# Two-layer graph network: graph attention, then masked multi-head attention, with layer norms

A Trainium2 kernel in raw Bass, and a series of changes to it. Each change is traced through the code, then its result is given.

Each engine has its own program that walks the 8 batches in turns, which PE, ACT and DVE divide into 32 slots, numbered 12 to 43, and counting semaphores tie the programs together. A turn overlaps three batches: layer 0 of batch `b + 2` (stage A), the normalised rows and projections of batch `b + 1` (stage B), and the layer 1 attention and output of batch `b`. PE computes products into PSUM, ACT and DVE evacuate and normalise them, Pool masks `p0` and forms low parts, residuals and powers, and SP moves data. The operands `p` and `v` of the second attention product are split into a high and a low part, and extra columns of ones in `vaug` give the softmax denominators. Guard values are collected on the way, and a slower general path runs when the flag in `general` is not zero.

## The inputs

The reference program's inputs, by name, type and shape:

~~~text
x: float32 [8, 1024, 128]
adj: int32 [1024, 1024]
L0_gnn_W: float32 [128, 128]
L0_gnn_a: float32 [256, 1]
L1_gnn_wq: float32 [128, 128]
L1_gnn_bq: float32 [128]
L1_gnn_wk: float32 [128, 128]
L1_gnn_bk: float32 [128]
L1_gnn_wv: float32 [128, 128]
L1_gnn_bv: float32 [128]
L1_gnn_wo: float32 [128, 128]
L1_gnn_bo: float32 [128]
~~~

## The kernel

This version passes the check below. Parts that the changes do not touch are left out, as marked.

~~~python
import concourse.bass as bass
from concourse import mybir
from contextlib import ExitStack
F32 = mybir.dt.float32
BF16 = mybir.dt.bfloat16
F8 = mybir.dt.float8e4
F32R = mybir.dt.float32r
I32 = mybir.dt.int32
ACT = mybir.ActivationFunctionType
ALU = mybir.AluOpType
AX = mybir.AxisListType
B, N, F = 8, 1024, 128
H, D = 4, 32
P = 128
T = N // P
HALF = 512
NH = N // HALF
U = H * T
SQ = 32
EPS = 1e-5
SLOPE = 0.2
MASKED = -1e30
TURN = 12
B1_AT = TURN + U - 2 * T
S_BUF, P_BUF = 2, 3
GROUP = 4
G = U // GROUP
H_JOBS = [(0, 3), (3, 6), (6, 8)]
A_JOBS = 2 + len(H_JOBS) + NH + 1
LN_LINKS = 5
S12_LIMIT = 32.0
SUM_LIMIT = 2.0 ** -60
class Chain:
    def __init__(self, engine, sem, start):
        self.engine, self.sem, self.at = engine, sem, start
    def __call__(self, instruction):
        instruction.then_inc(self.sem, 1)
        self.at = self.at + 1
        self.engine.wait_ge(self.sem, self.at)
class Steps:
    def __init__(self, names):
        self.before, self.total = {}, 0
        for name in names.split():
            name, _, dmas = name.partition("*")
            self.before[name] = self.total
            self.total += 16 * int(dmas) if dmas else 1
PREP0 = Steps("x_in*1 xT xT_out h h_out s2 s2_out")
NORM = " stats aggr eps pow norm store*1"
TILE0 = Steps("in*2 xT xT_out s1 s1_out z lrelu bias e max neg exp pT pT_out agg rec y" + NORM)
PREP1 = Steps("x_in*1 xT xT_out k k_out v v_out")
HEAD = Steps("s e max some neg exp pT pT_out agg least rec rec_some o")
TILE1 = Steps("in*2 xT xT_out q q_out bias " + " ".join(f"head{h}_{n}" for h in range(H) for n in HEAD.before)
              + " oT oT_out proj y bo" + NORM)
BATCH_STEPS = PREP0.total + T * TILE0.total + PREP1.total + T * TILE1.total
def build(nc, x, adj, W, a, wq, bq, wk, bk, wv, bv, wo, bo, ident_in, out):
    ctx = ExitStack()
    with ctx:
        def sb(name, shape, dt):
            return ctx.enter_context(nc.sbuf_tensor(name, shape, dt))
        def sem(name):
            return ctx.enter_context(nc.semaphore(name))
# ... lines 62 to 94 left out
        k_st = sb("k_st", [P, H, N], F32R)
        v_nat = sb("v_nat", [P, T, F], F32)
        vaug = sb("vaug", [P, H, T, P], F32R)
        work = sb("work", [P, 4, N], F32)
        pr = work[:, 0:2, :]
# ... lines 100 to 102 left out
        p_lo = sb("p_lo", [P, P_BUF, N], F32R)
        den_sq = sb("den_sq", [P, N // SQ], F32)
        rec_sq = sb("rec_sq", [P, N // SQ], F32)
        den_all = sb("den_all", [P, 2], F32)
        num = sb("num", [P, N], F32)
        w_nat = num[:, 0:5 * P].rearrange("p (i c) -> p i c", c=P)
        oT = sb("oT", [P, N], F32)
        x1res = sb("x1res", [P, T, F], F32)
        y1 = sb("y1", [P, T, F], F32)
        y1_flat = y1[:, :, :].rearrange("p t c -> p (t c)")
        stats = sb("stats", [P, 2, T, 6], F32)
        lnw = sb("lnw", [P, 2, 6, T], F32)
        pool_wait = sb("pool_wait", [P, T], F32)
        half_neg = sb("half_neg", [P, T], F32)
        s12_max = sb("s12_max", [P, T, 2], F32)
        den_min = sb("den_min", [P, 1], F32)
        poison = sb("poison", [P, T], F32)
        safe = sb("safe", [P, 4], F32)
        general = sb("general", [1, 1], I32)
        col = sb("col", [P, 8], F32)
        ps_s = [ctx.enter_context(nc.psum_tensor(f"ps_s{i}", [P, N], F32)) for i in range(2)]
        ps_o = [ctx.enter_context(nc.psum_tensor(f"ps_o{i}", [P, HALF], F32)) for i in range(2)]
        ps_ac = ctx.enter_context(nc.psum_tensor("ps_ac", [P, HALF], F32))
        ps_b = ctx.enter_context(nc.psum_tensor("ps_b", [P, HALF], F32))
        loaded = sem("loaded")
# ... lines 128 to 179 left out
        def unit(b, k):
            return b * U + k + 1
        def y1_count(b, j=0):
            return 1 + 2 * b + j
        def tile0(b, t):
            return 1 + b * BATCH_STEPS + PREP0.total + t * TILE0.total
        def prep1(b):
            return tile0(b, T)
        def tile1(b, t):
            return prep1(b) + PREP1.total + t * TILE1.total
        @block.sync
        def _(sync):
# ... lines 192 to 202 left out
            for t in range(T):
                nc.sync.dma_start(adj_in[:, t, :], adj_v[:, t, :]).then_inc(adj_loaded[t], 16)
            def held(count):
                return count if isinstance(count, int) else sync.snap(count)
            def load_x(b):
                rows = x_v[held(b)]
                sync.wait_ge(x_lonely, held(T * b))
                nc.sync.dma_start(xnat[:, :, :], rows).then_inc(x_loaded, 16)
            def stack(b, h, wait_scores=True):
                rows = slice(h * D, (h + 1) * D)
                parts, used = held(2 * NH * (b + 1)), held(unit(b - 1, T * (h + 1) - 1))
                if h == 0:
                    sync.wait_ge(qk_lo, parts)
                if wait_scores:
                    sync.wait_ge(s_ready, used)
                for r in range(4):
                    at = slice(r * D, (r + 1) * D)
                    nc.sync.dma_start(q_st[at, h, :].bitcast(F32), qk[rows, r % 2, :].bitcast(F32)).then_inc(stacked[h], 16)
                    nc.sync.dma_start(k_st[at, h, :].bitcast(F32), qk[rows, 2 + r // 2, :].bitcast(F32)).then_inc(stacked[h], 16)
            def store(b):
                rows, ready = out_v[held(b)], held(b + 1)
                sync.wait_ge(out_ready, ready)
                nc.sync.dma_start(rows, y1[:, :, :]).then_inc(out_stored, 16)
            def body(b, more_x, more_b):
                if more_b:
                    for h in range(H):
                        stack(b + 1, h)
                if more_x:
                    load_x(b + 3)
                store(b)
            def general_path():
                adj_t = adj.rearrange("(p t) m -> p t m", t=T)
                with sync.Fori(0, B) as b:
                    xb, ob = x_v[b], out_v[b]
                    sync.wait_ge(turn, 1 + b * BATCH_STEPS)
                    nc.sync.dma_start(xnat[:, :, :], xb).then_inc(turn, 16)
                    with sync.Fori(0, T) as t:
# ... lines 240 to 242 left out
                        sync.wait_ge(turn, tile0(b, t) + TILE0.before["store"])
                        nc.sync.dma_start(out_v[b, :, t, :], g_y).then_inc(turn, 16)
                    sync.wait_ge(turn, prep1(b))
                    nc.sync.dma_start(xnat[:, :, :], ob).then_inc(turn, 16)
                    with sync.Fori(0, T) as t:
                        sync.wait_ge(turn, tile1(b, t))
                        nc.sync.dma_start(g_adj, adj_t[:, t, :]).then_inc(turn, 16)
                        nc.sync.dma_start(g_x, out_v[b, :, t, :]).then_inc(turn, 16)
                        sync.wait_ge(turn, tile1(b, t) + TILE1.before["store"])
                        nc.sync.dma_start(out_v[b, :, t, :], g_y).then_inc(turn, 16)
                sync.wait_ge(turn, 1 + B * BATCH_STEPS)
            load_x(1)
# ... lines 255 to 268 left out
        def _(pe):
            mm, tr = nc.tensor.matmul, nc.tensor.transpose
            def setup():
                pe.wait_ge(loaded, 16 * 11)
                for i in range(4):
                    tr(ps_b[:, i * P:(i + 1) * P], w_nat[:, i, :], ident[:, :])
                last = tr(ps_ac[:, 0:P], w_nat[:, 4, :], ident[:, :])
                last.then_inc(set_pe, 1)
                pe.wait_ge(set_act, 2)
                mm(ps_ac[:, 0:2], w_t[:, 0, :], a12[:, :], start=True, stop=True).then_inc(set_pe, 1)
# ... lines 279 to 298 left out
            def a_start(b, j, c_before):
                if j:
                    pe.wait_ge(a_evac, A_JOBS * b + j)
                elif c_before is not None:
                    pe.wait_ge(y1_evac, y1_count(c_before))
# ... lines 304 to 316 left out
            def a_s1(b, c):
                a_start(b, 2 + len(H_JOBS) + c, None)
                for i in range(4):
                    last = tr(ps_ac[:, i * P:(i + 1) * P], s12[:, 4 * c + i, 0:1].to_broadcast([P, P]), ident[:, :])
                last.then_inc(a_job, 1)
            def a_mean(b):
                a_start(b, A_JOBS - 1, None)
                pe.wait_ge(hsum_ready, b + 1)
                mm(ps_ac[:, 0:F], mean_of[:, :], hsum[:, :], start=True, stop=True).then_inc(a_job, 1)
            def b1_half(b, i, bank_free):
# ... lines 327 to 329 left out
                if i == 0:
                    pe.wait_ge(p0_ready, T * (b + 1))
                    if bank_free is not None:
                        pe.wait_ge(v_evac, bank_free)
                elif nt == lo and half == 0:
                    pe.wait_ge(y0_evac, len(H_JOBS) * b + j)
                for t in range(half * T // 2, (half + 1) * T // 2):
                    last = mm(ps_b[:, (nt - lo) * (F + 1):(nt - lo + 1) * (F + 1)], p0[:, t, nt * P:(nt + 1) * P],
                              haug[:, t, :], start=t == 0, stop=t == T - 1)
                if nt == hi - 1 and half == 1:
                    last.then_inc(y0_job, 1)
            def b_x1T(b, j, y0_free):
                if j == 0:
                    pe.wait_ge(x1_ready, b + 1)
                    pe.wait_ge(y0_evac, y0_free)
                else:
                    pe.wait_ge(x1T_evac, 2 * b + j)
                for i in range(4):
                    last = tr(ps_b[:, i * P:(i + 1) * P], x1[:, 4 * j + i, :], ident[:, :])
                last.then_inc(b_job, 1)
            def b_qk(b, j):
                if j == 0:
                    pe.wait_ge(x1T_evac, 2 * (b + 1))
                else:
                    pe.wait_ge(qk_lo, 4 * b + j)
                mm(ps_b[:, :], w_t[:, 1 + j // NH, :], x1T[:, (j % NH) * HALF:(j % NH + 1) * HALF],
                   start=True, stop=True).then_inc(b_job, 1)
            def b_v(b, j):
                if j == 0:
                    pe.wait_ge(qk_lo, 4 * (b + 1))
                else:
                    pe.wait_ge(v_evac, 2 * b + j)
                for i in range(4):
                    t = 4 * j + i
                    last = mm(ps_b[:, i * P:(i + 1) * P], x1T[:, t * P:(t + 1) * P], w_t[:, 3, :],
                              start=True, stop=True)
                last.then_inc(b_job, 1)
# ... lines 367 to 380 left out
            def values(b, k):
                h, pair, g = k // T, k % GROUP, k // GROUP
                if k % T == 0:
                    pe.wait_ge(v_ready, H * b + h + 1)
                if pair == 0 and not (isinstance(b, int) and b == 0 and g < 2):
                    pe.wait_ge(o_evac, G * b + g - 1)
                pe.wait_ge(p_ready, unit(b, k))
                for i in range(2):
                    for part in (p_hi, p_lo):
                        last = mm(ps_o[g % 2][:, :], vaug[:, h, 2 * pair + i, :],
                                  part[:, k % P_BUF, i * HALF:(i + 1) * HALF],
                                  start=pair == 0 and i == 0 and part is p_hi,
                                  stop=pair == GROUP - 1 and i == 1 and part is p_lo)
                last.then_inc(pv_done, 1)
            def c_project(b, j, a_before):
                if j == 0:
                    pe.wait_ge(oT_ready, b + 1)
                    pe.wait_ge(a_evac, a_before)
                else:
                    pe.wait_ge(y1_evac, y1_count(b, j))
                for i in range(4):
                    t = 4 * j + i
                    last = mm(ps_ac[:, i * P:(i + 1) * P], oT[:, t * P:(t + 1) * P], w_t[:, 4, :],
                              start=True, stop=True)
                last.then_inc(c_job, 1)
            def body(b, now, stage_a, stage_b, after):
                first = isinstance(b, int) and b < 0
                for s in range(TURN, TURN + U):
                    k = s + 2
                    if now and k < U:
                        scores(b, k)
                    elif after and k >= U:
                        scores(b + 1, k - U)
                    if stage_a:
                        if s in (12, 13):
                            a_transpose(b + 2, s - 12, None if first else b)
                        if s in (14, 15, 16):
                            a_h(b + 2, s - 14)
                        if s in (18, 19):
                            a_s1(b + 2, s - 18)
                        if s == 20:
                            a_mean(b + 2)
                        if s >= B1_AT:
                            b1_half(b + 2, s - B1_AT, 2 * (b + 2))
                    if stage_b:
                        if s in (17, 18):
                            b_x1T(b + 1, s - 17, len(H_JOBS) * (b + 2))
                        if 19 <= s < 23:
                            b_qk(b + 1, s - 19)
                        if s in (23, 24):
                            b_v(b + 1, s - 23)
                    if now and s in (36, 38):
                        c_project(b, (s - 36) // 2, A_JOBS * (b + 3) if stage_a else A_JOBS * B)
                    if now and s < U:
                        values(b, s)
                    elif after and s >= U:
                        values(b + 1, s - U)
            setup()
            pe.wait_ge(set_dve, 2)
            for j in range(2):
                a_transpose(0, j, None)
            for j in range(len(H_JOBS)):
                a_h(0, j)
            for c in range(NH):
                a_s1(0, c)
# ... lines 446 to 457 left out
            def g_x_prep(steps, base):
                pe.wait_ge(turn, base + steps.before["xT"])
                for t in range(T):
                    last = tr(ps_s[0][:, t * P:(t + 1) * P], xnat[:, t, :], ident[:, :])
                last.then_inc(turn, 1)
            def g_tile_start(steps, base):
                pe.wait_ge(turn, base + steps.before["xT"])
                tr(ps_b[:, 0:P], g_x, ident[:, :]).then_inc(turn, 1)
# ... lines 466 to 529 left out
        def _(act):
            def setup():
                act.wait_ge(set_pe, 1)
                nc.scalar.copy(w_t[:, 0:4, :], ps_b[:, :].rearrange("p (i o) -> p i o", o=P)).then_inc(set_act, 1)
                nc.scalar.copy(w_t[:, 4, :], ps_ac[:, 0:P]).then_inc(set_act, 1)
# ... lines 535 to 539 left out
            def a_xT(b, j):
                act.wait_ge(a_job, A_JOBS * b + j + 1)
                nc.scalar.copy(xT[:, j * HALF:(j + 1) * HALF], ps_ac[:, :]).then_inc(a_evac, 1)
            def a_h(b, j):
                lo, hi = H_JOBS[j]
                act.wait_ge(a_job, A_JOBS * b + 2 + j + 1)
                if j == 0 and not (isinstance(b, int) and b == 0):
                    act.wait_ge(hsum_ready, b)
                    act.wait_ge(s12_chain, 2 * b)
                src = ps_ac[:, 0:(hi - lo) * (F + 2)].rearrange("p (t c) -> p t c", c=F + 2)
                nc.scalar.copy(haug[:, lo:hi, 0:F], src[:, :, 0:F])
                nc.scalar.copy(s12[:, lo:hi, :], src[:, :, F:F + 2]).then_inc(a_evac, 1)
            def a_exp(b):
                act.wait_ge(a_evac, A_JOBS * b + 2 + len(H_JOBS))
                if not (isinstance(b, int) and b == 0):
                    act.wait_ge(p0_raw, T * b)
                nc.scalar.activation(e_s2[:, :], s12[:, :, 1], ACT.Exp)
                nc.scalar.activation(e_s2s[:, :], s12[:, :, 1], ACT.Exp, scale=SLOPE).then_inc(e_ready, 1)
            def a_s1(b, c):
                act.wait_ge(a_job, A_JOBS * b + 2 + len(H_JOBS) + c + 1)
                nc.scalar.activation(e_s1[:, c * HALF:(c + 1) * HALF], ps_ac[:, :], ACT.Exp,
                                     scale=1.0 - SLOPE).then_inc(a_evac, 1)
            def a_mean(b):
                act.wait_ge(a_job, A_JOBS * (b + 1))
                nc.scalar.copy(hmean[:, :], ps_ac[:, 0:F]).then_inc(a_evac, 1)
            def b_x1T(b, j):
                act.wait_ge(b_job, 8 * b + j + 1)
                nc.scalar.copy(x1T[:, j * HALF:(j + 1) * HALF], ps_b[:, :]).then_inc(x1T_evac, 1)
            def b_qk(b, j):
                act.wait_ge(b_job, 8 * b + 2 + j + 1)
                if j == 0 and not (isinstance(b, int) and b == 0):
                    for h in range(H):
                        act.wait_ge(stacked[h], 16 * 8 * b)
                nc.scalar.activation(qk[:, 2 * (j // NH), (j % NH) * HALF:(j % NH + 1) * HALF], ps_b[:, :],
                                     ACT.Identity, bias=(bq_col, bk_col)[j // NH][:, :]).then_inc(qk_hi, 1)
            def b_v(b, h):
                act.wait_ge(v_evac, 2 * (b + 1))
                if not (isinstance(b, int) and b == 0):
                    act.wait_ge(pv_done, unit(b - 1, T * (h + 1) - 1))
                nc.scalar.copy(vaug[:, h, :, 0:D], v_nat[:, :, h * D:(h + 1) * D]).then_inc(v_hi, 1)
            def exp_unit(b, k):
                start = isinstance(b, int) and b == 0
# ... lines 582 to 585 left out
                if not (start and k < P_BUF):
                    act.wait_ge(pv_done, unit(b, k - (P_BUF if k >= U % P_BUF else U % P_BUF)))
                nc.scalar.activation(p_hi[:, k % P_BUF, :], ps_s[k % S_BUF][:, :], ACT.Exp,
                                     scale=float(D) ** -0.5).then_inc(p_hi_ready, 1)
            def group_out(b, g):
                h, c = g // NH, g % NH
                rows, cols = slice(h % 2 * 2 * D, (h % 2 + 1) * 2 * D), slice(c * HALF, (c + 1) * HALF)
                act.wait_ge(pv_done, unit(b, GROUP * (g + 1) - 1))
                if g % 4 == 0 and not (isinstance(b, int) and b == 0):
                    act.wait_ge(den_used, 2 * b - 1 + h // 2)
                nc.scalar.copy(low_den[rows, h // 2, cols], ps_o[g % 2][2 * D:4 * D, :]).then_inc(o_den, 1)
            def body(b, now, stage_a, stage_b, after):
                for s in range(TURN, TURN + U):
                    k = s + 1
                    if now and k < U:
                        exp_unit(b, k)
                    elif after and k >= U:
                        exp_unit(b + 1, k - U)
                    if s % GROUP == 0:
                        g = s // GROUP - 1
                        if now and g < G:
                            group_out(b, g)
                        elif after and g >= G:
                            group_out(b + 1, g - G)
                    if stage_a:
                        if s in (12, 13):
                            a_xT(b + 2, s - 12)
                        if s in (14, 15, 16):
                            a_h(b + 2, s - 14)
                        if s == 17:
                            a_exp(b + 2)
                        if s in (18, 19):
                            a_s1(b + 2, s - 18)
                        if s == 20:
                            a_mean(b + 2)
                    if stage_b:
                        if s in (17, 18):
                            b_x1T(b + 1, s - 17)
                        if 19 <= s < 23:
                            b_qk(b + 1, s - 19)
                        if s in (25, 26, 27):
                            b_v(b + 1, s - 25)
                        if s == 34:
                            b_v(b + 1, 3)
# ... lines 630 to 643 left out
            body(B - 1, True, False, False, False)
            def g_step(steps, base, name, dst, src, **bias):
                act.wait_ge(turn, base + steps.before[name])
                if bias:
                    nc.scalar.activation(dst, src, ACT.Identity, **bias).then_inc(turn, 1)
                else:
                    nc.scalar.copy(dst, src).then_inc(turn, 1)
            def g_exp(steps, base, name, scale):
                act.wait_ge(turn, base + steps.before[name + "exp"])
# ... lines 653 to 681 left out
        def _(dve):
            v = nc.vector
            def setup():
                v.memset(ones16[:, :], 1.0)
                v.memset(mean_of[:, :], 1.0 / N)
                v.memset(half_neg[:, :], -0.5)
                v.memset(s12_max[:, :, :], 0.0)
                v.memset(den_min[:, :], 1.0).then_inc(y1_evac, 1)
                v.memset(poison[:, :], 0.0).then_inc(out_stored, 1)
                v.memset(haug[:, :, F:F + 1], 1.0)
                v.memset(vaug[:, :, :, :].bitcast(F32), 1.0)
                dve.wait_ge(loaded, 16 * 11)
                v.tensor_copy(w_aug[:, 0:F], w_nat[:, 0, :])
                v.tensor_scalar(masked_diag[:, :], ident[:, :], -MASKED, None, ALU.mult)
                v.tensor_copy(ident16[:, :], ident[:, :]).then_inc(set_dve, 1)
                dve.wait_ge(set_pe, 2)
                v.tensor_copy(w_aug[:, F:F + 2], ps_ac[:, 0:2]).then_inc(set_dve, 1)
            def setup_adj():
                for t in range(T):
                    dve.wait_ge(adj_loaded[t], 16)
                    v.tensor_scalar(adj01[:, t, :], adj_in[:, t, :], 0.0, None, ALU.not_equal).then_inc(set_dve, 1)
# ... lines 703 to 715 left out
            def a_hsum(b):
                dve.wait_ge(a_evac, A_JOBS * b + 2 + len(H_JOBS))
                v.tensor_reduce(hsum[:, :], haug[:, :, 0:F].rearrange("p t c -> p c t"), AX.X,
                                ALU.add).then_inc(hsum_ready, 1)
            def a_guard(b):
                link = Chain(dve, s12_chain, 2 * b)
                link(v.tensor_tensor(s12_max[:, :, :], s12_max[:, :, :], s12[:, :, :], ALU.max))
                link(v.scalar_tensor_tensor(out=s12_max[:, :, :], in0=s12[:, :, :], scalar=-1.0,
                                            in1=s12_max[:, :, :], op0=ALU.mult, op1=ALU.max))
            def a_weights(b, t):
                if t == 0:
                    dve.wait_ge(a_evac, A_JOBS * (b + 1))
                    dve.wait_ge(e_ready, b + 1)
                v.tensor_scalar(p0[:, t, :], e_s1[:, :], e_s2[:, t:t + 1], e_s2s[:, t:t + 1],
                                ALU.mult, ALU.max).then_inc(p0_raw, 1)
            def a_lonely(b, t):
                v.scalar_tensor_tensor(out=y0[:, t, :], in0=hmean[:, :], scalar=lonely[:, t:t + 1],
                                       in1=xnat[:, t, :], op0=ALU.mult, op1=ALU.add).then_inc(x_lonely, 1)
            def y0_rows(b, j):
                lo, hi = H_JOBS[j]
                sums = ps_b[:, 0:(hi - lo) * (F + 1)].rearrange("p (t c) -> p t c", c=F + 1)
                dve.wait_ge(y0_job, len(H_JOBS) * b + j + 1)
                link = Chain(dve, rec_chain, 2 * (len(H_JOBS) * b + j))
                link(v.tensor_tensor(rec0[:, lo:hi], sums[:, :, F], lonely[:, lo:hi], ALU.add))
                link(v.reciprocal(rec0[:, lo:hi], rec0[:, lo:hi]))
                dve.wait_ge(x_lonely, T * b + hi)
                for i, t in enumerate(range(lo, hi)):
                    last = v.scalar_tensor_tensor(out=y0[:, t, :], in0=sums[:, i, 0:F], scalar=rec0[:, t:t + 1],
                                                  in1=y0[:, t, :], op0=ALU.mult, op1=ALU.add)
                last.then_inc(y0_evac, 1)
                dve.wait_ge(y0_evac, len(H_JOBS) * b + j + 1)
                for t in range(lo, hi):
                    last = v.bn_stats(stats[:, 0, t, :], y0[:, t, :])
                last.then_inc(stats_ready[0], 1)
            def ln_variance(b, layer):
                link = Chain(dve, ln_chain[layer], LN_LINKS * b)
                dve.wait_ge(stats_ready[layer], (len(H_JOBS), 2)[layer] * (b + 1))
                even, odd = stats[:, layer, :, 0:3], stats[:, layer, :, 3:6]
                w = lnw[:, layer]
                v.tensor_tensor(w[:, 0, :], even[:, :, 1], odd[:, :, 1], ALU.add)
                v.tensor_tensor(w[:, 2, :], even[:, :, 2], odd[:, :, 2], ALU.add)
                link(v.tensor_tensor(w[:, 1, :], even[:, :, 1], odd[:, :, 1], ALU.subtract))
                link(v.scalar_tensor_tensor(out=w[:, 3, :], in0=w[:, 1, :], scalar=0.25, in1=w[:, 1, :],
                                            op0=ALU.mult, op1=ALU.mult))
                link(v.tensor_scalar(w[:, 3, :], w[:, 3, :], EPS, None, ALU.add))
                link(v.tensor_scalar(w[:, 0, :], w[:, 0, :], 0.5, None, ALU.mult))
                v.scalar_tensor_tensor(out=w[:, 4, :], in0=w[:, 2, :], scalar=1.0 / F, in1=w[:, 3, :],
                                       op0=ALU.mult, op1=ALU.add).then_inc(var_ready[layer], 1)
                dve.wait_ge(var_ready[layer], b + 1)
                link(v.scalar_tensor_tensor(out=poison[:, :], in0=w[:, 4, :], scalar=0.0, in1=poison[:, :],
                                            op0=ALU.mult, op1=ALU.add))
            def ln_apply(b, layer, src, dst):
                dve.wait_ge(rstd_ready[layer], b + 1)
                w = lnw[:, layer]
                for t in range(T):
                    last = v.tensor_scalar(dst[:, t, :], src[:, t, :], w[:, 0, t:t + 1], w[:, 5, t:t + 1],
                                           ALU.subtract, ALU.mult)
                return last
            def x1_rows(b):
                if not (isinstance(b, int) and b == 0):
                    dve.wait_ge(x1res_ready, b)
                ln_apply(b, 0, y0, x1).then_inc(x1_ready, 1)
            def qk_low(b, j):
                col = slice((j % NH) * HALF, (j % NH + 1) * HALF)
                dve.wait_ge(qk_hi, 4 * b + j + 1)
                if j == 0 and not (isinstance(b, int) and b == 0):
                    for h in range(H):
                        dve.wait_ge(stacked[h], 16 * 8 * b)
                v.scalar_tensor_tensor(out=qk[:, 2 * (j // NH) + 1, col], in0=ps_b[:, :],
                                       scalar=(bq_col, bk_col)[j // NH][:, :], in1=qk[:, 2 * (j // NH), col],
                                       op0=ALU.add, op1=ALU.subtract).then_inc(qk_lo, 1)
            def v_rows(b, j):
                dve.wait_ge(b_job, 8 * b + 6 + j + 1)
                if j == 0 and not (isinstance(b, int) and b == 0):
                    dve.wait_ge(v_ready, H * b)
                v.tensor_tensor(v_nat[:, 4 * j:4 * j + 4, :], ps_b[:, :].rearrange("p (t c) -> p t c", c=F),
                                bv_bc[:, :].unsqueeze(1).to_broadcast([P, 4, F]), ALU.add).then_inc(v_evac, 1)
            def low_part(b, k):
                dve.wait_ge(p_hi_ready, unit(b, k))
                v.tensor_tensor(p_lo[:, k % P_BUF, :], pr[:, k % 2, :], p_hi[:, k % P_BUF, :],
                                ALU.subtract).then_inc(p_ready, 1)
            def group_out(b, g):
                rows, cols = slice(g // NH * D, (g // NH + 1) * D), slice(g % NH * HALF, (g % NH + 1) * HALF)
                h = g // NH
                dve.wait_ge(o_den, G * b + g + 1)
                v.tensor_tensor(num[rows, cols], ps_o[g % 2][0:D, :], low_den[h % 2 * 2 * D:(h % 2 * 2 + 1) * D, h // 2, cols],
                                ALU.add).then_inc(o_evac, 1)
            def den_squares(b, i):
                link = Chain(dve, den_used, 2 * b + i)
                dve.wait_ge(o_den, G * b + G // 2 * (i + 1))
                v.memset(den_all[:, :], 0.0)
                link(v.transpose(oT[:, :], low_den[:, i, :]))
                for h in range(2 * i, 2 * i + 2):
                    rows = slice((h % 2 * 2 + 1) * D, (h % 2 * 2 + 2) * D)
                    last = v.tensor_tensor(den_sq[h * D:(h + 1) * D, :], oT[rows, 0:N:SQ], lonely_sq[rows, :], ALU.add)
                last.then_inc(den_sq_ready, 1)
            def den_reciprocals(b):
                link = Chain(dve, o_chain, 2 * b)
                dve.wait_ge(den_sq_ready, 2 * (b + 1))
                v.tensor_reduce(den_all[:, 0:1], den_sq[:, :], AX.X, ALU.min)
                v.tensor_reduce(den_all[:, 1:2], den_sq[:, :], AX.X, ALU.add)
                link(v.reciprocal(rec_sq[:, :], den_sq[:, :]))
                v.tensor_tensor(den_min[:, :], den_min[:, :], den_all[:, 0:1], ALU.min)
                v.scalar_tensor_tensor(out=poison[:, 0:1], in0=den_all[:, 1:2], scalar=0.0,
                                       in1=poison[:, 0:1], op0=ALU.mult, op1=ALU.add)
                link(v.transpose(oT[:, :], rec_sq[:, :].unsqueeze(2).to_broadcast([P, N // SQ, SQ])))
            def batch_out(b):
                dve.wait_ge(o_evac, G * (b + 1))
                v.tensor_tensor(oT[:, :], num[:, :], oT[:, :], ALU.mult).then_inc(oT_ready, 1)
            def y1_rows(b, j):
                dve.wait_ge(c_job, 2 * b + j + 1)
                if j == 0:
                    dve.wait_ge(x1res_ready, b + 1)
                    dve.wait_ge(out_stored, 1 + 16 * b)
                ts = slice(4 * j, 4 * j + 4)
                v.tensor_tensor(y1[:, ts, :], ps_ac[:, :].rearrange("p (t c) -> p t c", c=F), x1res[:, ts, :],
                                ALU.add).then_inc(y1_evac, 1)
                dve.wait_ge(y1_evac, y1_count(b, j + 1))
                for t in range(4 * j, 4 * j + 4):
                    last = v.bn_stats(stats[:, 1, t, :], y1[:, t, :])
                last.then_inc(stats_ready[1], 1)
            def body(b, now, stage_a, stage_b, after):
                for s in range(TURN, TURN + U):
                    if now and s < U:
                        low_part(b, s)
                    elif after and s >= U:
                        low_part(b + 1, s - U)
                    if s % GROUP == 1:
                        g = s // GROUP - 1
                        if now and g < G:
                            group_out(b, g)
                        elif after and g >= G:
                            group_out(b + 1, g - G)
                    if stage_b:
                        if s == 12:
                            ln_variance(b + 1, 0)
                        if s == 14:
                            x1_rows(b + 1)
                        if 19 <= s < 23:
                            qk_low(b + 1, s - 19)
                        if s in (23, 24):
                            v_rows(b + 1, s - 23)
                    if stage_a:
                        if s == 17:
                            a_hsum(b + 2)
                        if s == 18:
                            a_guard(b + 2)
                        if 20 <= s < 28:
                            a_weights(b + 2, s - 20)
                        if 22 <= s < 30:
                            a_lonely(b + 2, s - 22)
                        for j, (_, hi) in enumerate(H_JOBS):
                            if s == B1_AT + 2 * hi - 1:
                                y0_rows(b + 2, j)
                    if now:
                        if s == 25:
                            den_squares(b, 0)
                        if s == 33:
                            den_squares(b, 1)
                            den_reciprocals(b)
                        if s == 34:
                            batch_out(b)
                        if s == 36:
                            y1_rows(b, 0)
                        if s == 38:
                            y1_rows(b, 1)
                            ln_variance(b, 1)
                        if s == 40:
                            ln_apply(b, 1, y1, y1).then_inc(out_ready, 1)
            setup()
            setup_adj()
            a_hsum(0)
            a_guard(0)
            setup_masks()
            setup_degrees()
            for t in range(T):
                a_weights(0, t)
            for t in range(T):
                a_lonely(0, t)
            for j in range(len(H_JOBS)):
                y0_rows(0, j)
# ... lines 897 to 912 left out
            def in_tiles(row):
                return row.rearrange("p (q t) -> p t q", t=T)
            def by_tile(row):
                return row.rearrange("p (t q) -> p t q", t=T)
            def g_step(steps, base, name):
                dve.wait_ge(turn, base + steps.before[name])
            def g_norm(steps, base):
# ... lines 920 to 926 left out
                g_step(steps, base, "norm")
                v.tensor_scalar(g_y, g_y, col[:, 5:6], col[:, 7:8], ALU.subtract, ALU.mult).then_inc(turn, 1)
            def g_max(steps, base, name, scale):
                g_step(steps, base, name + "max")
# ... lines 931 to 935 left out
                if name:
                    v.scalar_tensor_tensor(out=col[:, 1:2], in0=col[:, 0:1], scalar=-scale, in1=col[:, 3:4],
                                           op0=ALU.mult, op1=ALU.mult).then_inc(turn, 1)
                else:
                    v.tensor_scalar(col[:, 1:2], col[:, 0:1], -scale, None, ALU.mult).then_inc(turn, 1)
            def g_layer0_tile(b, t):
                base = tile0(b, t)
# ... lines 943 to 947 left out
                g_step(TILE0, base, "bias")
                v.tensor_scalar(by_tile(g_bias), in_tiles(g_adj), 1.0, 1e9, ALU.subtract, ALU.mult).then_inc(turn, 1)
                g_step(TILE0, base, "e")
                v.tensor_tensor(g_e, g_z, g_bias, ALU.add).then_inc(turn, 1)
# ... lines 952 to 955 left out
                v.scalar_tensor_tensor(out=g_y, in0=ps_b[:, 0:F], scalar=col[:, 2:3], in1=g_x,
                                       op0=ALU.mult, op1=ALU.add).then_inc(turn, 1)
                g_norm(TILE0, base)
            def g_layer1_tile(b, t):
                base = tile1(b, t)
                g_step(TILE1, base, "bias")
                v.tensor_scalar(by_tile(g_bias), in_tiles(g_adj), 0.0, MASKED, ALU.is_equal, ALU.mult).then_inc(turn, 1)
                for h in range(H):
                    name = f"head{h}_"
# ... lines 965 to 971 left out
                    g_step(TILE1, base, name + "rec_some")
                    v.tensor_tensor(col[:, 2:3], col[:, 2:3], col[:, 3:4], ALU.mult).then_inc(turn, 1)
                    g_step(TILE1, base, name + "o")
                    v.tensor_scalar(g_o[:, h * D:(h + 1) * D], ps_b[:, 0:D], col[:, 2:3], None,
                                    ALU.mult).then_inc(turn, 1)
                g_step(TILE1, base, "y")
                v.tensor_tensor(g_y, ps_b[:, 0:F], g_x, ALU.add).then_inc(turn, 1)
# ... lines 979 to 981 left out
            def general_path():
                dve.wait_ge(out_stored, 1 + 16 * B)
                v.tensor_scalar(g_wa2, ones16[:, :], w_aug[:, F + 1:F + 2], None, ALU.mult).then_inc(end_chain, 1)
                dve.wait_ge(end_chain, 5)
                with dve.Fori(0, B) as b:
# ... lines 987 to 989 left out
                    v.tensor_tensor(g_v[:, :, :], ps_s[0][:, :].rearrange("p (t c) -> p t c", c=F),
                                    bv_bc[:, :].unsqueeze(1).to_broadcast([P, T, F]), ALU.add).then_inc(turn, 1)
                    with dve.Fori(0, T) as t:
                        g_layer1_tile(b, t)
            dve.wait_ge(turn, 1)
            unsafe = dve.value_load(general[0:1, 0:1])
            with dve.If(unsafe != 0):
                general_path()
        @block.gpsimd
        def _(pool):
            def weights(b, t):
                pool.wait_ge(p0_raw, T * b + t + 1)
                nc.gpsimd.memset(pool_wait[:, t:t + 1], 0.0)
                nc.gpsimd.tensor_tensor(p0[:, t, :], p0[:, t, :], mask01[:, t, :],
                                        ALU.mult).then_inc(p0_ready, 1)
            def rstd(b, layer):
                pool.wait_ge(var_ready[layer], b + 1)
                nc.gpsimd.tensor_tensor(lnw[:, layer, 5, :], lnw[:, layer, 4, :], half_neg[:, :],
                                        ALU.pow).then_inc(rstd_ready[layer], 1)
            def residual(b):
                pool.wait_ge(x1_ready, b + 1)
                if not (isinstance(b, int) and b == 0):
                    pool.wait_ge(y1_evac, y1_count(b))
                nc.gpsimd.tensor_tensor(x1res[:, :, :], x1[:, :, :],
                                        bo_bc[:, :].unsqueeze(1).to_broadcast([P, T, F]),
                                        ALU.add).then_inc(x1res_ready, 1)
            def v_low(b, h):
                pool.wait_ge(v_hi, H * b + h + 1)
                nc.gpsimd.tensor_tensor(vaug[:, h, :, 2 * D:3 * D], v_nat[:, :, h * D:(h + 1) * D],
                                        vaug[:, h, :, 0:D].bitcast(F32), ALU.subtract).then_inc(v_ready, 1)
            def body(b, now, stage_a, stage_b):
                if stage_b:
                    rstd(b + 1, 0)
                if stage_a:
                    for t in range(T):
                        weights(b + 2, t)
                if stage_b:
                    for h in range(H):
                        v_low(b + 1, h)
                if now:
                    rstd(b, 1)
                if stage_b:
                    residual(b + 1)
            for t in range(T):
                weights(0, t)
            body(-1, False, True, True)
            with pool.Fori(0, B - 2) as b:
                body(b, True, True, True)
            body(B - 2, True, False, True)
            body(B - 1, True, False, False)
            def g_pow(steps, base):
                pool.wait_ge(turn, base + steps.before["pow"])
                nc.gpsimd.tensor_tensor(col[:, 7:8], col[:, 7:8], half_neg[:, 0:1], ALU.pow).then_inc(turn, 1)
            def general_path():
                with pool.Fori(0, B) as b:
                    with pool.Fori(0, T) as t:
                        g_pow(TILE0, tile0(b, t))
                    with pool.Fori(0, T) as t:
                        g_pow(TILE1, tile1(b, t))
            pool.wait_ge(turn, 1)
            unsafe = pool.value_load(general[0:1, 0:1])
            with pool.If(unsafe != 0):
                general_path()
_INS = ["x", "adj", "L0_gnn_W", "L0_gnn_a", "L1_gnn_wq", "L1_gnn_bq", "L1_gnn_wk", "L1_gnn_bk",
        "L1_gnn_wv", "L1_gnn_bv", "L1_gnn_wo", "L1_gnn_bo"]
def kernel(**inputs):
# ... lines 1056 to 1061 left out
    args = [nc.dram_tensor(n, v.shape, mybir.dt.from_np(v.dtype), kind="ExternalInput").ap()
            for n, v in arrays.items()]
    out = nc.dram_tensor("out_dram", (B, N, F), F32, kind="ExternalOutput").ap()
# ... lines 1065 to 1068 left out
~~~

## The check

Each version is built for the chip and then run in the instruction-level simulator with its race detector on. The run must end, and the outputs must be finite and agree with the reference within bounds. A version can fail by a data race (a PSUM bank conflict among them), a semaphore race, a deadlock, NaN or inf, wrong values, a read of memory that it has not written, or a refusal by the build. The simulator fills memory that was never written with NaN and refuses most reads of bytes that still belong to an earlier tile.

## Change 1, to the kernel above

~~~diff
--- before.py
+++ after.py
@@ -112,7 +112,7 @@
         y1_flat = y1[:, :, :].rearrange("p t c -> p (t c)")
         stats = sb("stats", [P, 2, T, 6], F32)
         lnw = sb("lnw", [P, 2, 6, T], F32)
-        pool_wait = sb("pool_wait", [P, T], F32)
+        pool_wait = sb("pool_wait", [P, 1], F32)
         half_neg = sb("half_neg", [P, T], F32)
         s12_max = sb("s12_max", [P, T, 2], F32)
         den_min = sb("den_min", [P, 1], F32)
@@ -999,7 +999,7 @@
         def _(pool):
             def weights(b, t):
                 pool.wait_ge(p0_raw, T * b + t + 1)
-                nc.gpsimd.memset(pool_wait[:, t:t + 1], 0.0)
+                nc.gpsimd.memset(pool_wait[:, :], 0.0)
                 nc.gpsimd.tensor_tensor(p0[:, t, :], p0[:, t, :], mask01[:, t, :],
                                         ALU.mult).then_inc(p0_ready, 1)
             def rstd(b, layer):
~~~

The change shrinks `pool_wait` from `T` columns to one, so that every `memset` in `weights` writes the same column. Two things are to be checked: whether successive `memset` writes to the one column of `pool_wait` are ordered with no semaphore between them, and whether the `tensor_tensor` on `p0` still runs only after the `p0_raw` count that `weights` waits for.

In `weights(0, 0)` Pool waits for `p0_raw` 1, runs the `memset`, then the product on `p0`, which raises `p0_ready`. `weights(0, 1)` waits for `p0_raw` 2 and its `memset` writes the same column. That count comes from DVE's `a_weights(0, 0)` and `a_weights(0, 1)`, whose only waits, at `t == 0`, are on `a_evac` and `e_ready`, both raised by ACT. `p0_ready` is awaited by PE in `b1_half`. No semaphore carries the first `memset`'s completion back to Pool before the second, so the two writes rest on queue order alone. The Trainium skill's "GPSIMD Engine Reference" says consecutive Pool instructions are no barrier between the cores, and the detector asks for a wait.

A chip would not be harmed: by the same page each core serves its own 16 partitions, one instruction after the other, and both writes store 0.0.

The `tensor_tensor` stands behind the same `pool.wait_ge(p0_raw, T * b + t + 1)`, a count that includes `a_weights(b, t)`, so that place holds. The unordered writes of `pool_wait` are a data race.

Verdict: it fails with a data race.

Result: the version failed with a data race.

~~~text
RaceCondition: Single-core race (core 0)
WRITE(pool_wait) without proper synchronization with prior op WRITE(pool_wait) which is Pool instruction #5, but this WRITE is only synchronized with Pool instructions through #4.
Prior Instruction I-4567 :  PL Memset wait:S[p0_raw]>=1 out=[dt.float32@pool_wait_set:[[1, 128], [1, 1]]] mode=Const constant=0 
Current Instruction I-4570 :  PL Memset wait:S[p0_raw]>=2 out=[dt.float32@pool_wait_set:[[1, 128], [1, 1]]] mode=Const constant=0 
~~~

## Change 2, to the kernel above

~~~diff
--- before.py
+++ after.py
@@ -21,6 +21,7 @@
 SLOPE = 0.2
 MASKED = -1e30
 TURN = 12
+C_AT = 37
 B1_AT = TURN + U - 2 * T
 S_BUF, P_BUF = 2, 3
 GROUP = 4
@@ -220,7 +221,7 @@
                     nc.sync.dma_start(q_st[at, h, :].bitcast(F32), qk[rows, r % 2, :].bitcast(F32)).then_inc(stacked[h], 16)
                     nc.sync.dma_start(k_st[at, h, :].bitcast(F32), qk[rows, 2 + r // 2, :].bitcast(F32)).then_inc(stacked[h], 16)
             def store(b):
-                rows, ready = out_v[held(b)], held(b + 1)
+                rows, ready = out_v[held(b)], held(2 * (b + 1))
                 sync.wait_ge(out_ready, ready)
                 nc.sync.dma_start(rows, y1[:, :, :]).then_inc(out_stored, 16)
             def body(b, more_x, more_b):
@@ -339,8 +340,8 @@
                 if nt == hi - 1 and half == 1:
                     last.then_inc(y0_job, 1)
             def b_x1T(b, j, y0_free):
+                pe.wait_ge(x1_ready, 2 * b + j + 1)
                 if j == 0:
-                    pe.wait_ge(x1_ready, b + 1)
                     pe.wait_ge(y0_evac, y0_free)
                 else:
                     pe.wait_ge(x1T_evac, 2 * b + j)
@@ -429,8 +430,8 @@
                             b_qk(b + 1, s - 19)
                         if s in (23, 24):
                             b_v(b + 1, s - 23)
-                    if now and s in (36, 38):
-                        c_project(b, (s - 36) // 2, A_JOBS * (b + 3) if stage_a else A_JOBS * B)
+                    if now and s in (C_AT, C_AT + 2):
+                        c_project(b, (s - C_AT) // 2, A_JOBS * (b + 3) if stage_a else A_JOBS * B)
                     if now and s < U:
                         values(b, s)
                     elif after and s >= U:
@@ -764,17 +765,17 @@
                 dve.wait_ge(var_ready[layer], b + 1)
                 link(v.scalar_tensor_tensor(out=poison[:, :], in0=w[:, 4, :], scalar=0.0, in1=poison[:, :],
                                             op0=ALU.mult, op1=ALU.add))
-            def ln_apply(b, layer, src, dst):
+            def ln_apply(b, layer, j, src, dst):
                 dve.wait_ge(rstd_ready[layer], b + 1)
                 w = lnw[:, layer]
-                for t in range(T):
+                for t in range(4 * j, 4 * j + 4):
                     last = v.tensor_scalar(dst[:, t, :], src[:, t, :], w[:, 0, t:t + 1], w[:, 5, t:t + 1],
                                            ALU.subtract, ALU.mult)
                 return last
-            def x1_rows(b):
-                if not (isinstance(b, int) and b == 0):
+            def x1_rows(b, j):
+                if j == 0 and not (isinstance(b, int) and b == 0):
                     dve.wait_ge(x1res_ready, b)
-                ln_apply(b, 0, y0, x1).then_inc(x1_ready, 1)
+                ln_apply(b, 0, j, y0, x1).then_inc(x1_ready, 1)
             def qk_low(b, j):
                 col = slice((j % NH) * HALF, (j % NH + 1) * HALF)
                 dve.wait_ge(qk_hi, 4 * b + j + 1)
@@ -797,6 +798,8 @@
             def group_out(b, g):
                 rows, cols = slice(g // NH * D, (g // NH + 1) * D), slice(g % NH * HALF, (g % NH + 1) * HALF)
                 h = g // NH
+                if g == 0 and not (isinstance(b, int) and b == 0):
+                    dve.wait_ge(oT_ready, b)
                 dve.wait_ge(o_den, G * b + g + 1)
                 v.tensor_tensor(num[rows, cols], ps_o[g % 2][0:D, :], low_den[h % 2 * 2 * D:(h % 2 * 2 + 1) * D, h // 2, cols],
                                 ALU.add).then_inc(o_evac, 1)
@@ -849,8 +852,8 @@
                     if stage_b:
                         if s == 12:
                             ln_variance(b + 1, 0)
-                        if s == 14:
-                            x1_rows(b + 1)
+                        if s in (14, 15):
+                            x1_rows(b + 1, s - 14)
                         if 19 <= s < 23:
                             qk_low(b + 1, s - 19)
                         if s in (23, 24):
@@ -862,26 +865,27 @@
                             a_guard(b + 2)
                         if 20 <= s < 28:
                             a_weights(b + 2, s - 20)
-                        if 22 <= s < 30:
-                            a_lonely(b + 2, s - 22)
+                        if B1_AT <= s < B1_AT + T // 2:
+                            for t in range(2 * (s - B1_AT), 2 * (s - B1_AT) + 2):
+                                a_lonely(b + 2, t)
                         for j, (_, hi) in enumerate(H_JOBS):
                             if s == B1_AT + 2 * hi - 1:
                                 y0_rows(b + 2, j)
                     if now:
-                        if s == 25:
+                        if s == 30:
                             den_squares(b, 0)
                         if s == 33:
                             den_squares(b, 1)
+                        if s == 34:
                             den_reciprocals(b)
-                        if s == 34:
+                        if s == 35:
                             batch_out(b)
-                        if s == 36:
-                            y1_rows(b, 0)
-                        if s == 38:
-                            y1_rows(b, 1)
+                        if s in (C_AT, C_AT + 2):
+                            y1_rows(b, (s - C_AT) // 2)
+                        if s == C_AT + 3:
                             ln_variance(b, 1)
-                        if s == 40:
-                            ln_apply(b, 1, y1, y1).then_inc(out_ready, 1)
+                        if s in (C_AT + 5, C_AT + 6):
+                            ln_apply(b, 1, s - C_AT - 5, y1, y1).then_inc(out_ready, 1)
             setup()
             setup_adj()
             a_hsum(0)
~~~

The change splits both `ln_apply` layers into halves with two `x1_ready` and `out_ready` increments per batch, and moves several DVE and PE steps to other slots. Two things are to be checked: whether `group_out`'s new wait on `oT_ready` is always met by a `batch_out` issued earlier, and whether `residual`, waiting for `x1_ready` at `b + 1`, reads `x1` only after both halves are written.

`num` is read by `batch_out` and rewritten by the next batch's `group_out`. In the DVE body `g = s // GROUP - 1` in slots with `s % GROUP == 1`, so `group_out(b + 1, 0)` falls in slot 37, while `batch_out(b)` falls in slot 35. `batch_out` raises `oT_ready` once per batch, so batches 0 to b give b + 1, the count asked of batch b + 1; integer batch 0 skips the wait. The raising instruction stands earlier on the same queue and waits for `o_evac` only up to `group_out(b, 7)` of slot 33. The wait is always met.

For batch c, `x1_ready` ends at 2c + 2, and `residual(c)` asks for c + 1, which for c = 0 is one half. Pool's body puts `v_low(c, 3)` ahead of it, waiting for `v_hi` 4c + 4. ACT's `b_v` raises that after `v_evac` 2c + 2. DVE's `v_rows(c, 1)` raises that after `b_job` 8c + 8, and this PE job stands behind the wait of `b_x1T(c, 1)` for `x1_ready` 2c + 2. Both halves are written before `residual` reads them.

Verdict: it passes the check.

Result: the version passed the check.

## Change 3, on top of change 2

~~~diff
--- before.py
+++ after.py
@@ -1003,7 +1003,7 @@
         def _(pool):
             def weights(b, t):
                 pool.wait_ge(p0_raw, T * b + t + 1)
-                nc.gpsimd.memset(pool_wait[:, t:t + 1], 0.0)
+                nc.gpsimd.tensor_tensor(pool_wait[:, t:t + 1], half_neg[:, 0:1], half_neg[:, 0:1], ALU.mult)
                 nc.gpsimd.tensor_tensor(p0[:, t, :], p0[:, t, :], mask01[:, t, :],
                                         ALU.mult).then_inc(p0_ready, 1)
             def rstd(b, layer):
@@ -1019,7 +1019,7 @@
                                         ALU.add).then_inc(x1res_ready, 1)
             def v_low(b, h):
                 pool.wait_ge(v_hi, H * b + h + 1)
-                nc.gpsimd.tensor_tensor(vaug[:, h, :, 2 * D:3 * D], v_nat[:, :, h * D:(h + 1) * D],
+                nc.gpsimd.tensor_tensor(vaug[:, h, :, D:2 * D], v_nat[:, :, h * D:(h + 1) * D],
                                         vaug[:, h, :, 0:D].bitcast(F32), ALU.subtract).then_inc(v_ready, 1)
             def body(b, now, stage_a, stage_b):
                 if stage_b:
~~~

The change replaces the `pool_wait` memset in `weights` with a product of `half_neg` columns, and has `v_low` write columns `D:2 * D` of `vaug`. Two things are to be checked: whether `half_neg` is written before `weights` first reads it, and whether the columns of `vaug` that `v_low` fills produce the `ps_o` rows that both `group_out` functions take as the low part.

`v.memset(half_neg[:, :], -0.5)` is in DVE's `setup`, which ends by raising `set_dve` to 2. PE holds `a_transpose(0, j)` behind `pe.wait_ge(set_dve, 2)`; those jobs lead through ACT to `a_evac` 8, for which `a_weights(0, 0)` waits before it raises `p0_raw` to 1. `weights(0, 0)` waits for that count, so `half_neg` is written before it is read.

`vaug` is set to 1.0 in all 128 columns, and ACT's `b_v` fills 0 to 31 with the high part of v. `v_low` now fills 32 to 63, so columns 64 to 127 hold 1.0. In `values`, `vaug` is the stationary operand, so column c produces row c of `ps_o`: rows 32 to 63 carry the low part, rows 64 to 127 the plain sum of p.

ACT's `group_out` copies rows `2 * D:4 * D`, 64 to 127, into `low_den`, and DVE's `group_out` adds the first 32 of them to rows `0:D`. Each numerator gains its own denominator, and the low part is lost. After `batch_out` a row with neighbours is about 1 too large in every feature, so the output values are wrong.

Verdict: it gives wrong values.

Result: the version gave wrong values.

~~~text
output 0 (8, 1024, 128): relative error 4.127e-01 (under 2e-2 is asked for); farthest at (3, 338, 47): 1.1834617853164673 for 2.865955114364624
~~~

## Change 4, on top of change 2

This one passes the check and is taken as given; a later change starts from it.

~~~diff
--- before.py
+++ after.py
@@ -1003,7 +1003,7 @@
         def _(pool):
             def weights(b, t):
                 pool.wait_ge(p0_raw, T * b + t + 1)
-                nc.gpsimd.memset(pool_wait[:, t:t + 1], 0.0)
+                nc.gpsimd.tensor_tensor(pool_wait[:, t:t + 1], half_neg[:, 0:1], half_neg[:, 0:1], ALU.mult)
                 nc.gpsimd.tensor_tensor(p0[:, t, :], p0[:, t, :], mask01[:, t, :],
                                         ALU.mult).then_inc(p0_ready, 1)
             def rstd(b, layer):
@@ -1011,7 +1011,7 @@
                 nc.gpsimd.tensor_tensor(lnw[:, layer, 5, :], lnw[:, layer, 4, :], half_neg[:, :],
                                         ALU.pow).then_inc(rstd_ready[layer], 1)
             def residual(b):
-                pool.wait_ge(x1_ready, b + 1)
+                pool.wait_ge(x1_ready, 2 * (b + 1))
                 if not (isinstance(b, int) and b == 0):
                     pool.wait_ge(y1_evac, y1_count(b))
                 nc.gpsimd.tensor_tensor(x1res[:, :, :], x1[:, :, :],
~~~

## Change 5, to the kernel above

~~~diff
--- before.py
+++ after.py
@@ -862,13 +862,14 @@
                             a_guard(b + 2)
                         if 20 <= s < 28:
                             a_weights(b + 2, s - 20)
-                        if 22 <= s < 30:
-                            a_lonely(b + 2, s - 22)
+                        if B1_AT <= s < B1_AT + T // 2:
+                            for t in range(2 * (s - B1_AT), 2 * (s - B1_AT) + 2):
+                                a_lonely(b + 2, t)
                         for j, (_, hi) in enumerate(H_JOBS):
                             if s == B1_AT + 2 * hi - 1:
                                 y0_rows(b + 2, j)
                     if now:
-                        if s == 25:
+                        if s == 30:
                             den_squares(b, 0)
                         if s == 33:
                             den_squares(b, 1)
~~~

The change runs `a_lonely` two tiles per slot from `B1_AT`, and moves `den_squares(b, 0)` from slot 25 to slot 30. Two things are to be checked: whether each `y0` row from `a_lonely` is complete before `y0_rows` adds to it, and whether `den_squares(b, 1)` overwrites `oT` only after `den_squares(b, 0)` has finished reading it.

`B1_AT` is 12 + 32 - 16 = 28, so slots 28 to 31 issue `a_lonely` for tiles 0 to 7, two in each. `y0_rows` falls in slots `B1_AT + 2 * hi - 1`, which are 33, 39 and 43. Each `a_lonely` still raises `x_lonely` by one in the order of t, and `y0_rows` waits for `x_lonely` at `T * b + hi` before its first addition to `y0`. For `hi` of 3, 6 and 8 this covers tiles below `hi`, so every row is complete, and the increments were issued earlier on the queue.

`den_squares(b, 0)` in slot 30 transposes into `oT`, waits through `link`, and then reads it in two additions. In slot 31 DVE issues `low_part(b, 31)`, behind those reads. Its `p_ready` releases PE's `values(b, 31)`, whose `pv_done` releases ACT's `group_out(b, 7)`, which raises `o_den` to 8b + 8. `den_squares(b, 1)` in slot 33 waits for exactly `G * b + G // 2 * 2` = 8b + 8 before its transpose. The overwriting of `oT` therefore follows the reads.

Verdict: it passes the check.

Result: the version passed the check.

## Change 6, on top of change 4

~~~diff
--- before.py
+++ after.py
@@ -340,8 +340,8 @@
                 if nt == hi - 1 and half == 1:
                     last.then_inc(y0_job, 1)
             def b_x1T(b, j, y0_free):
-                pe.wait_ge(x1_ready, 2 * b + j + 1)
                 if j == 0:
+                    pe.wait_ge(x1_ready, b + 1)
                     pe.wait_ge(y0_evac, y0_free)
                 else:
                     pe.wait_ge(x1T_evac, 2 * b + j)
~~~

The change makes `b_x1T` wait on `x1_ready` only for `j == 0`, with the count `b + 1` in place of `2 * b + j + 1`. Two things are to be checked: whether `x1_ready` at `b + 1` means that the first half of `x1` for batch `b` is written, and whether the `x1T_evac` wait for `j == 1` ensures that the second half is.

In the version it starts from, `x1_rows(b, 0)` writes tiles 0 to 3 of `x1` and `x1_rows(b, 1)` tiles 4 to 7, each raising `x1_ready` by one. For batch 0 the new count b + 1 is 1, which is the first half exactly. For batch b of 1 or more, the 2b earlier increments already reach b + 1; there `values(b - 1, 16)` precedes on PE, and its `p_ready` comes from `low_part` in DVE's slot 16, behind `x1_rows` in slots 14 and 15. The first half is covered.

`b_x1T(0, 1)` waits only for `x1T_evac` 1. ACT raises that after copying the transposes of tiles 0 to 3, and those waited for `x1_ready` 1. The chain ends at `x1_rows(0, 0)`. Batch 0 is stage B of the turn with `b` = -1, where no batch before it runs `values`, so `p_ready` gives no order either.

PE can therefore read `x1[:, 4, :]` while DVE has yet to write it in `x1_rows(0, 1)`: a data race on `x1`, and on a chip a real one.

Verdict: it fails with a data race.

Result: the version failed with a data race.

~~~text
RaceCondition: Single-core race (core 0)
READ(x1) without proper synchronization with prior op WRITE(x1) which is DVE instruction #86, but this READ is only synchronized with DVE instructions through #85.
Prior Instruction I-3448 : DVE TensorScalarPtr wait:S[rstd_ready0]>=1 out=[dt.float32@x1_set+512:[[1024, 128], [1, 128]]] in=[dt.float32@y0_set+512:[[1024, 128], [1, 128]], dt.float32@lnw_set+4:[[96, 128], [1, 1]], dt.float32@lnw_set+44:[[96, 128], [1, 1]]] op0=AluOpType.subtract reverse0=False op1=AluOpType.mult reverse1=False apply_transpose=False is_tensor_scalar_addr=False is_scalar_tensor_tensor=False is_tensor_tensor_scan=False negate_second_output=False 
[cut]
~~~
